# A change to a kernel

A Trainium2 kernel in raw Bass. Each change is traced through the code before it is run; then its result is given, and at the end why.

## The inputs

From the reference program:

~~~python
kernel_name = 'mk_conv_attn_hybrid_d4_conv_nchw512_r4_b388df'
~~~

The reference program's inputs, by name, type and shape:

~~~text
x: float32 [16, 128, 16, 16]
L0_conv_wq_r: float32 [128]
L0_conv_wv_r: float32 [64, 128]
L0_conv_w_up: float32 [128, 64]
L0_conv_wq_l: float32 [64, 128]
L0_conv_wv_l: float32 [64, 128]
L1_conv_W_fc: float32 [384, 128]
L1_conv_b_fc: float32 [384]
L1_conv_W_last: float32 [128, 128]
L1_conv_b_last: float32 [128]
L2_attn_Wq: float32 [128, 128]
L2_attn_Wk: float32 [128, 128]
L2_attn_Wv: float32 [128, 128]
L2_attn_Wo: float32 [128, 128]
L2_ffn_gate_weight: float32 [16, 128]
L2_ffn_w1: float32 [16, 512, 128]
L2_ffn_w2: float32 [16, 128, 512]
L3_attn_Wq: float32 [128, 128]
L3_attn_Wk: float32 [128, 128]
L3_attn_Wv: float32 [128, 128]
L3_attn_Wo: float32 [128, 128]
L3_attn_bo: float32 [128]
L3_ffn_Ws: float32 [128, 8]
L3_ffn_bs: float32 [8]
L3_ffn_W1: float32 [8, 128, 512]
L3_ffn_b1: float32 [8, 512]
L3_ffn_W2: float32 [8, 512, 128]
L3_ffn_b2: float32 [8, 128]
~~~

## The kernel

This version passes the check below. Parts that the changes do not touch are left out, as marked.

~~~python
import concourse.bass as bass
from concourse import mybir
from contextlib import ExitStack, contextmanager
FP32 = mybir.dt.float32
FP32R = mybir.dt.float32r
BF16 = mybir.dt.bfloat16
INT32 = mybir.dt.int32
UINT32 = mybir.dt.uint32
ALU = mybir.AluOpType
ACT = mybir.ActivationFunctionType
AX = mybir.AxisListType
C = 128
IMAGES, N = 16, 256
TOKENS = IMAGES * N
TILES = TOKENS // 128
H, D = 8, 16
# ... lines 17 to 19 left out
F = 512
FC = F // 128
E2, K2 = 16, 2
E3, K3 = 8, 1
GN_EPS, LN_EPS, LINEAR_EPS = 1e-5, 1e-5, 0.001
MASKED = -1e30
def slot_tiles(experts, taken):
# ... lines 27 to 47 stand in the diff
        count[0] += 1
        instruction.then_inc(sem, 1)
        engine.wait_ge(sem, count[0])
    return link
def spatial_gate(nc, x, x_in, w, xf, tokens, consts, ps):
    with stage(nc, "gate") as (sb, sem):
# ... lines 54 to 56 left out
        mean, dev, square, spread, rstd, peak, total, pooled, gate, summed, vw, halves = (
# ... lines 58 to 63 left out
        turned = sb("turned", [128, 3, 128])
# ... lines 65 to 99 left out
        with nc.Block() as block:
            @block.tensor
            def _(pe):
                for i, name in enumerate(("wv_r", "w_up", "wq_l")):
                    rows, cols = w[name].shape
# ... lines 105 to 131 left out
                nc.tensor.transpose(ps[0:C2, 4, 0:IMAGES], q_small[:], consts["ident"][0:IMAGES, 0:IMAGES])\
# ... lines 133 to 158 left out
            def _(act):
                act.wait_ge(var_ready, 1)
                nc.scalar.activation(square, dev, ACT.Sqrt).then_inc(std_ready, 1)
                for m in range(IMAGES // 2):
# ... lines 163 to 165 left out
                    for a in range(2):
                        b = 2 * m + a
                        last = nc.scalar.activation(prob[:, m % 2, a, :], ps[:, 1 + m % 2, a * N:(a + 1) * N], ACT.Exp,
                                                    bias=peak[:, b:b + 1], accum_out=total[:, b:b + 1])
                    last.then_inc(prob_ready, 1)
                act.wait_ge(small_on_pe, 2)
                nc.scalar.activation(gate, ps[:, 0, 32:32 + IMAGES], ACT.Sigmoid).then_inc(small_on_act, 1)
# ... lines 173 to 182 left out
                for m in range(IMAGES // 2 + 2):
                    if m + 1 < IMAGES // 2:
                        take_place(m + 1)
                    if 1 <= m <= IMAGES // 2:
                        act.wait_ge(out_ready, m)
                        nc.scalar.activation(xf[:, (2 * m - 2) * N:2 * m * N], out[:, (m - 1) % 2, :],
                                             ACT.Copy).then_inc(xf_ready, 1)
                    if m >= 2:
                        act.wait_ge(out_turned, m - 1)
                        nc.scalar.activation(tokens[:, 4 * m - 8:4 * m - 4, :].rearrange("p a c -> p (a c)"),
# ... lines 193 to 198 stand in the diff
                        pool.wait_ge(pooled_part, m - 1)
                    nc.gpsimd.tensor_tensor(weighted[:, m % 2], prob[:, m % 2], xn[:, 2 * m:2 * m + 2, :],
                                            ALU.mult).then_inc(weighted_ready, 1)
                for m in range(IMAGES // 2):
                    pool.wait_ge(gated_ready, m + 1)
                    if m >= 2:
                        pool.wait_ge(xf_ready, m - 1)
                        pool.wait_ge(out_turned, m - 1)
                    nc.gpsimd.tensor_tensor(out[:, m % 2, :], gated[:, m % 2].rearrange("p a n -> p (a n)"),
                                            x[:, 2 * m:2 * m + 2, :].rearrange("p b n -> p (b n)"),
                                            ALU.add).then_inc(out_ready, 1)
            @block.vector
            def _(dve):
# ... lines 212 to 215 left out
                nc.vector.tensor_copy(turned[:, 2, 0:C2], ps[:, 7, 256:256 + C2]).then_inc(weights_ready, 1)
                nc.vector.tensor_copy(wq_wide[:], w["wq_r"][:, 0:1].to_broadcast([128, 128])).then_inc(weights_ready, 1)
                for b in range(IMAGES):
                    if b % 4 == 0:
                        dve.wait_ge(x_in[b // 4], 16)
                    last = nc.vector.bn_stats(stats[:, b, :], x[:, b, :])
                last.then_inc(stats_ready, 1)
# ... lines 223 to 226 left out
                last = nc.vector.tensor_tensor(dev, even, odd, ALU.subtract)
                last.then_inc(mean_ready, 1)
# ... lines 229 to 238 left out
                nc.vector.tensor_tensor(spread, spread, square, ALU.add).then_inc(spread_ready, 1)
                dve.wait_ge(grouped, 2)
                nc.vector.tensor_scalar(dev, ps[:, 0, 0:IMAGES], 1.0 / N, GN_EPS, ALU.mult,
                                        ALU.add).then_inc(var_ready, 1)
                dve.wait_ge(std_ready, 1)
                link(nc.vector.reciprocal(rstd, square))
                for b in range(IMAGES):
                    nc.vector.tensor_scalar(xn[:, b, :], x[:, b, :], group_mean[:, b:b + 1], rstd[:, b:b + 1],
                                            ALU.subtract, ALU.mult).then_inc(xn_ready, 1)
# ... lines 248 to 296 left out
def attend(nc, xf, tokens, rows, table, weights, consts, q_bias, key_scales, v_bias, o_bias, pick, window_mask, gate,
           logits, ps):
    ident = consts["ident"]
# ... lines 300 to 303 left out
    COUNT = 2 * IMAGES
    SLOTS = 4 * COUNT
    SCORE, KEY_SCORE, PROJECT, HEADS, TURN, MISC = 0, 2, 4, 5, 6, 7
    with stage(nc, "attend") as (sb, sem):
# ... lines 308 to 371 left out
        def tiles(m):
            return (2 * (m % 2), 2 * (m % 2) + 1), m // 2
        with nc.Block() as block:
            @block.sync
            def _(sp):
                sp.wait_ge(zero_row_set, 1)
                sp.dma_start(table[0:1, :], zero_row[:]).then_inc(table_written, 16)
                for k in range(IMAGES):
                    sp.wait_ge(rows_ready, IMAGES + k + 1)
                    sp.dma_start(table[1 + N * k:1 + N * (k + 1), :].rearrange("(a p) c -> p a c", p=128),
                                 rows[:, 2 * k:2 * k + 2, :]).then_inc(table_written, 16)
                sp.wait_ge(table_written, 16 * (IMAGES + 1))
            @block.gpsimd
            def _(pool):
                nc.gpsimd.memset(zero_row[:], 0.0).then_inc(zero_row_set, 1)
                nc.gpsimd.memset(parts[:].bitcast(FP32), 0.0).then_inc(zeros_set, 1)
                nc.gpsimd.memset(vaug[:], 0.0).then_inc(zeros_set, 1)
# ... lines 389 to 394 stand in the diff
                                            o_bias[:, None, :].to_broadcast([128, 8, C]), ALU.add)\
                        .then_inc(bias_added, 1)
# ... lines 397 to 408 left out
                def normalise_rows(n):
# ... lines 410 to 415 left out
                    for a in range(2):
                        t = 2 * image(n) + a
                        last = nc.gpsimd.tensor_scalar(rows[:, t, :], tokens[:, t, :], spread[:, n % 2, a, 0:1],
                                                       rstd[:, n % 2, a:a + 1], ALU.subtract, ALU.mult)
                    last.then_inc(rows_ready, 1)
# ... lines 421 to 426 left out
            def _(pe):
# ... lines 428 to 450 left out
                def score_pairs(s):
# ... lines 452 to 462 left out
                    def by_query(i, piece):
                        n, m = s // 4, s % 4
                        groups, odd = tiles(m)
                        rows = slice(32 * groups[i], 32 * groups[i] + 32)
                        a, from_, width, at = piece
# ... lines 468 to 470 left out
                    def less_maximum(i, block):
                        n, m = t // 4, t % 4
                        groups, odd = tiles(m)
                        rows = slice(32 * groups[i], 32 * groups[i] + 32)
                        b, from_, width, at = block
# ... lines 476 to 675 left out
            def _(dve):
# ... lines 677 to 681 left out
                def take_values(n):
# ... lines 683 to 689 left out
                    for a in range(2):
                        out = vaug[:, n % 3, a, :, :, 0:16]
                        got = ps[:, PROJECT, a * 128:(a + 1) * 128].rearrange("p (r g d) -> p g r d", g=2, d=D)
                        if windowed(n):
                            last = nc.vector.tensor_copy(out, got)
                        else:
                            last = nc.vector.tensor_tensor(
                                out, got, v_bias[:].rearrange("p (r g d) -> p g r d", g=2, d=D), ALU.add)
                    last.then_inc(vaug_ready, 1)
                def maximum(s):
# ... lines 700 to 702 left out
                    last = nc.vector.tensor_reduce(out=negmax[:, s // 4 % 2, :, r:r + 2, odd].rearrange("p a r -> p r a"),
# ... lines 704 to 719 left out
                def normalise(n):
                    dve.wait_ge(heads_turned, n + 1)
                    turned = ps[:, TURN, :].rearrange("p (g a r d) -> p g a r d", g=2, a=2, r=4)
# ... lines 723 to 727 left out
                    for a in range(2):
                        nc.vector.tensor_tensor(
                            normed[:, a].rearrange("p (r g d) -> p g r d", g=2, d=D), turned[:, :, a, :, 0:16],
                            recip[:].rearrange("p (g a r) -> p g a r", g=2, a=2)[:, :, a, :, None]
                            .to_broadcast([128, 2, 4, 16]), ALU.mult).then_inc(normed_ready, 1)
                def add_out(n):
# ... lines 734 to 736 left out
                    at = tokens[:, 2 * image(n):2 * image(n) + 2, :]
                    nc.vector.tensor_tensor(at, at, ps[:, PROJECT, N:2 * N].rearrange("p (a c) -> p a c", a=2),
                                            ALU.add).then_inc(tokens_ready, 1)
                def measure_rows(n):
                    dve.wait_ge(tokens_ready, n + 1)
                    for a in range(2):
                        last = nc.vector.bn_stats(stats[:, n % 2, a, :], tokens[:, 2 * image(n) + a, :])
                    last.then_inc(stats_ready, 1)
# ... lines 745 to 747 left out
                    for a in range(2):
                        last = nc.vector.bn_aggr(spread[:, n % 2, a, :], stats[:, n % 2, a, :])
                    last.then_inc(spread_ready, 1)
# ... lines 751 to 757 left out
                for s in range(4 * (COUNT + 7)):
# ... lines 759 to 772 left out
                    if j == 3:
                        if runs(n + 1):
# ... lines 775 to 781 stand in the diff
    with stage(nc, "linear") as (sb, sem):
        full = sb("full", [128, 2, 2, N])
# ... lines 784 to 836 left out
            return 0 <= n < IMAGES
        SLOTS = range(-6, 2 * (IMAGES + 6))
# ... lines 839 to 844 stand in the diff
                                 rows[:, 2 * n:2 * n + 2, :]).then_inc(table_written, 16)
                sp.wait_ge(table_written, 16 * IMAGES)
            @block.gpsimd
            def _(pool):
                nc.gpsimd.memset(power[:], -0.5).then_inc(zeros_set, 1)
# ... lines 850 to 855 stand in the diff
                        .then_inc(added, 1)
                    pool.wait_ge(added, n + 1)
                    nc.gpsimd.tensor_tensor(out[:, n % 2], out[:, n % 2], power[:], ALU.pow).then_inc(done, 1)
                def add_bias(n):
                    pool.wait_ge(in_normed, n + 1)
                    at = tokens[:, 2 * n:2 * n + 2, :]
# ... lines 862 to 880 left out
            def _(pe):
# ... lines 882 to 1078 left out
            def _(dve):
# ... lines 1080 to 1130 left out
                def add_out(n):
# ... lines 1132 to 1134 left out
                    at = tokens[:, 2 * n:2 * n + 2, :]
# ... lines 1136 to 1160 left out
BODY = 8
# ... lines 1162 to 1171 left out
def take_turned(nc, act, xT, turned, up_done, xT_ready, ps, bank, s, r):
    act.wait_ge(turned, s + 1)
    if past(s, 4):
        act.wait_ge(up_done, s - 3)
    nc.scalar.activation(xT[:, r % 4, :], ps[:, bank + r % 2, 0:128], ACT.Copy).then_inc(xT_ready, 1)
def fetch_weights(nc, dve, weights, own, ring, tile_expert, used, own_ready, s, r):
    e = dve.value_load(tile_expert[0:1, bass.ds(s, 1)], min_val=0, max_val=weights.shape[1] - 1)
    if past(s, ring):
        dve.wait_ge(used, s - ring + 1)
# ... lines 1181 to 1188 left out
        mm = nc.tensor.matmul(ps[:, bank + r % 2, c * 128:(c + 1) * 128], own[:, r % ring, c * 128:(c + 1) * 128],
                              xT[:, r % 4, :], start=True, stop=True)
    mm.then_inc(up_done, 1)
def ordering(nc, sb, sem, experts, taken, tiles, given, bias, consts, tile_expert, source, ps, spare, weight,
             counts=None, tile_choice=None, target=None):
    CHUNK = 16
    CHUNKS = taken * TILES // CHUNK
    COUNT, TOTAL, INDEX = 0, 1, 6
# ... lines 1197 to 1200 left out
    logits = sb("logits", wide) if bias is not None else given
# ... lines 1202 to 1207 left out
    number16 = sb("number16", [128, 128], BF16)
# ... lines 1209 to 1213 left out
    place = sb("place", [128, taken, TILES])
    place_int = sb("place_int", [128, 3, taken, TILES], INT32)
    lane16 = sb("lane16", [128, taken, TILES], BF16)
    tile16 = sb("tile16", [128, taken, TILES], BF16)
    room, room_too = (kept.bitcast(BF16) for kept in spare)
# ... lines 1219 to 1225 stand in the diff
    own_expert = sb("own_expert", [128, 1])
    share = sb("share", [128, TILES])
    counts_cast = sem("counts_cast")
# ... lines 1229 to 1232 left out
    tile_hot_ready = sem("tile_hot_ready")
    own_numbers = sem("own_numbers")
    tile_numbers = sem("tile_numbers")
# ... lines 1236 to 1239 left out
    def over(ap, shape=None):
        return ap.to_broadcast(shape or wide)
    def cast_constants(pool):
        nc.gpsimd.tensor_tensor(before16[:], consts["before"][:], consts["ones"][:], ALU.subtract)
        nc.gpsimd.tensor_copy(ones16[:], consts["ones"][:])
        nc.gpsimd.tensor_copy(number16[:], consts["tile"][:])
# ... lines 1246 to 1258 stand in the diff
        flat = select[:].rearrange("p t e -> p e t")
        for bank, of in ((COUNT, before16), (TOTAL, ones16)):
            mm = nc.tensor.matmul(ps[:, bank, 0:TILES * experts].rearrange("p (e t) -> p e t", e=experts), of[:],
                                  flat, start=True, stop=True)
        mm.then_inc(counted, 1)
    def invert(pe):
        for q in range(CHUNKS):
# ... lines 1266 to 1273 stand in the diff
        act.wait_ge(gap_ready, 1)
        if taken == 2:
            nc.scalar.activation(first[:], first[:], ACT.Exp).then_inc(exp_ready, 1)
# ... lines 1277 to 1284 left out
    def choose(dve):
# ... lines 1286 to 1305 left out
        if taken == 2:
            nc.vector.tensor_tensor(select[:], chosen[0][:], chosen[1][:], ALU.add).then_inc(chosen_ready, 1)
# ... lines 1308 to 1311 left out
    def order(dve):
# ... lines 1313 to 1334 left out
        for q in range(CHUNKS):
            k, at = q // (TILES // CHUNK), q % (TILES // CHUNK) * CHUNK
# ... lines 1337 to 1340 left out
            nc.vector.tensor_tensor(tile_hot[:, q % 2], over(number16[:, None, 0:tiles], [128, CHUNK, tiles]),
                                    over(tile16[:, k, at:at + CHUNK, None], [128, CHUNK, tiles]), ALU.is_equal)\
                .then_inc(tile_hot_ready, 1)
# ... lines 1344 to 1350 stand in the diff
        link(dve, nc.vector.scalar_tensor_tensor(out=found[:, 1, :], in0=ps[:, INDEX, tiles:2 * tiles], scalar=128.0,
                                                 in1=found[:, 0, :], op0=ALU.mult, op1=ALU.add))
        nc.vector.tensor_copy(source[:], found[:, 1, :]).then_inc(source_ready, 1)
        if target is not None:
            link(dve, nc.vector.tensor_scalar(found[:, 0, :], found[:, 1, :], 0.0, 2.0 * TOKENS, ALU.is_equal,
                                              ALU.mult))
# ... lines 1357 to 1386 left out
def expert_sums(nc, table, spare, logits, w1_raw, w1T, arrived, tile_expert, weight, inverse, tile_choice, partial, consts,
                ps):
    RING = BODY
    with stage(nc, "sums") as (sb, sem):
# ... lines 1391 to 1397 left out
        turned, xT_ready, own_ready, up_done, hidden_ready, summed = (
            sem(n) for n in ("turned", "xT_ready", "own_ready", "up_done", "hidden_ready", "summed"))
        (cast_constants, number_tiles, count, invert, exponential, choose, order, weigh_choices,
         source_ready) = ordering(nc, sb, sem, E2, K2, S2, logits, None, consts, tile_expert, source, ps, spare, weight,
                                  inverse, tile_choice)
        TURN, UP, W1 = 0, 2, 2
        def inside(s):
            return not isinstance(s, int) or s < S2
        with nc.Block() as block:
# ... lines 1407 to 1413 stand in the diff
                        pool.wait_ge(turned, s - RING + 1)
                    nc.gpsimd.indirect_dma_start(
                        out=xs[:, s % RING, :], out_offset=None, in_=table[:, :],
                        in_offset=bass.IndirectOffsetOnAxis(ap=source[:, s:s + 1], axis=0))\
                        .then_inc(loaded[s % RING], 16)
            @block.tensor
            def _(pe):
                def turn_weights(experts):
                    for e in experts:
                        if e >= 4:
                            pe.wait_ge(w1_taken, e - 3)
                        for k in range(FC):
                            mm = nc.tensor.transpose(ps[:, W1 + e % 4, k * 128:(k + 1) * 128],
                                                     w1_raw[:, e * FC + k, :], consts["ident"][:])
                        mm.then_inc(w1_turned, 1)
                def turn(s, r):
                    pe.wait_ge(loaded[r], 2 * s + 16 - 2 * r)
                    if past(s, 2):
                        pe.wait_ge(xT_ready, s - 1)
                    nc.tensor.transpose(ps[:, TURN + r % 2, 0:128], xs[:, r, :], consts["ident"][:])\
                        .then_inc(turned, 1)
                pe.wait_ge(arrived, 32)
                turn_weights(range(8))
                count(pe)
                turn_weights(range(8, E2))
                invert(pe)
                pe.wait_ge(w1_taken, E2)
                turn(0, 0)
                turn(1, 1)
                def step(s, r):
                    if inside(s + 2):
                        turn(s + 2, (r + 2) % BODY)
                    multiply_up(nc, pe, own, 4, xT, own_ready, xT_ready, hidden_ready, up_done, ps, UP, s, r)
                slot_loop(pe, S2, step)
            @block.scalar
            def _(act):
                def take_weights(e):
                    act.wait_ge(w1_turned, e + 1)
                    nc.scalar.activation(w1T[:, e, :], ps[:, W1 + e % 4, :], ACT.Copy).then_inc(w1_taken, 1)
# ... lines 1453 to 1458 stand in the diff
                take(1, 1)
                def step(s, r):
                    if inside(s + 2):
                        take(s + 2, (r + 2) % BODY)
                    act.wait_ge(up_done, s + 1)
                    if past(s, 2):
                        act.wait_ge(summed, s - 1)
                    nc.scalar.activation(hidden[:, r % 2, :], ps[:, UP + r % 2, :], ACT.Silu).then_inc(hidden_ready, 1)
                slot_loop(act, S2, step)
            @block.vector
            def _(dve):
                def fetch(s, r):
                    fetch_weights(nc, dve, w1T, own, 4, tile_expert, up_done, own_ready, s, r)
                def total(s, r):
                    dve.wait_ge(hidden_ready, s + 1)
                    nc.vector.tensor_reduce(out=partial[:, bass.ds(s, 1), :].rearrange("p s c -> p (s c)"),
                                            in_=hidden[:, r % 2, :].rearrange("p (c n) -> p c n", c=FC),
                                            axis=AX.X, op=ALU.add).then_inc(summed, 1)
                choose(dve)
                order(dve)
                dve.wait_ge(w1_taken, E2)
                for s in range(3):
                    fetch(s, s)
                weigh_choices(dve)
                def step(s, r):
                    if inside(s + 3):
                        fetch(s + 3, (r + 3) % BODY)
                    if past(s, 1):
                        total(s - 1, (r - 1) % BODY)
                slot_loop(dve, S2, step)
                total(S2 - 1, BODY - 1)
def mix_means(nc, partial, tile_choice, w2, inverse, weight, tokens, consts, ps):
    PARTS = TILES * E2 // 128
    PER = 128 // E2
    with stage(nc, "mix") as (sb, sem):
# ... lines 1494 to 1498 left out
        partial_high, partial_low = sb("partial_high", [S2, F], FP32R), sb("partial_low", [S2, F], FP32R)
        choice = sb("choice", [S2, E2], FP32R)
        partial_turned, high_ready, low_ready, summed, product_done = (
            sem(n) for n in ("partial_turned", "high_ready", "low_ready", "summed", "product_done"))
        turned, weightT_ready, means_ready, means_turned, spread_ready, mixed, added, chained = (
# ... lines 1504 to 1509 stand in the diff
                    mm = nc.tensor.transpose(ps[:, 0, g * 128:(g + 1) * 128],
                                             weight[:, g * PER:(g + 1) * PER, :].rearrange("p t e -> p (t e)"),
                                             consts["ident"][:])
                mm.then_inc(turned, 1)
                for c in range(FC):
                    mm = nc.tensor.transpose(ps[0:S2, 1, c * 128:(c + 1) * 128], partial[:, :, c], consts["ident"][:])
# ... lines 1516 to 1527 left out
                nc.tensor.transpose(ps[:, 1, 0:128], means[:].rearrange("p j e -> p (j e)"),
                                    consts["ident"][:]).then_inc(means_turned, 1)
                pe.wait_ge(spread_ready, 1)
                flat = spread[:].rearrange("p j c -> p (j c)")
                for g in range(PARTS):
                    for a in range(2):
                        i = 2 * g + a
                        if i >= 4:
                            pe.wait_ge(added, i - 3)
# ... lines 1537 to 1539 left out
            def _(act):
                act.wait_ge(turned, 1)
                nc.scalar.activation(weightT[:].rearrange("p g t -> p (g t)"), ps[:, 0, :],
                                     ACT.Copy).then_inc(weightT_ready, 1)
                act.wait_ge(partial_turned, 1)
                nc.scalar.activation(partial_high[:], ps[0:S2, 1, :], ACT.Copy).then_inc(high_ready, 1)
            @block.vector
            def _(dve):
                link = link_on(dve, chained)
                dve.wait_ge(partial_turned, 1)
                nc.vector.tensor_copy(choice[:], tile_choice[0:S2, :]).then_inc(low_ready, 1)
                dve.wait_ge(high_ready, 1)
                nc.vector.tensor_tensor(partial_low[:], ps[0:S2, 1, :], partial_high[:].bitcast(FP32),
                                        ALU.subtract).then_inc(low_ready, 1)
                for e in range(E2):
                    dve.wait_ge(summed, e + 1)
                    if e >= 1:
                        dve.wait_ge(product_done, e)
                    nc.vector.scalar_tensor_tensor(out=product[:], in0=ps[:, 2 + e % 6, :], scalar=inverse[:, e:e + 1],
                                                   in1=w2[:, e, :], op0=ALU.mult, op1=ALU.mult,
                                                   accum_out=means[:, 0, e:e + 1]).then_inc(product_done, 1)
                dve.wait_ge(product_done, E2)
                nc.vector.tensor_copy(means[:, 1:PER, :], means[:, 0:1, :].to_broadcast([128, PER - 1, E2]))\
                    .then_inc(means_ready, 1)
                dve.wait_ge(means_turned, 1)
                link(nc.vector.tensor_copy(meansT[:], ps[:, 1, 0:128]))
                for j in range(PER):
                    last = nc.vector.tensor_scalar(spread[:, j, :], meansT[:], consts["part"][:, j:j + 1], None,
                                                   ALU.mult)
                last.then_inc(spread_ready, 1)
                for i in range(2 * PARTS):
                    dve.wait_ge(mixed, i + 1)
                    at = tokens[:, 4 * i:4 * i + 4, :]
# ... lines 1573 to 1579 stand in the diff
        target = sb("target", [128, S3], UINT32)
        xs = sb("xs", [128, BODY, C])
        xT = sb("xT", [128, 4, 128])
        own = sb("own", [128, BODY, experts.shape[2]])
        at_w2, at_b1, at_b2 = F, F + FC * C, F + FC * C + FC
        before = sb("before", [128, 2, F])
        hidden = sb("hidden", [128, 4, F])
        y = sb("y", [128, BODY, C])
        loaded = [sem(f"loaded{r}") for r in range(BODY)]
        stored = [sem(f"stored{r}") for r in range(BODY)]
        bias_turned, bias_ready = sem("bias_turned"), sem("bias_ready")
        turned, xT_ready, own_ready, up_done, before_ready, hidden_ready, down_done, y_ready = (
            sem(n) for n in ("turned", "xT_ready", "own_ready", "up_done", "before_ready", "hidden_ready",
                             "down_done", "y_ready"))
# ... lines 1594 to 1600 stand in the diff
            @block.gpsimd
            def _(pool):
                def gather(s):
                    if s >= BODY:
                        pool.wait_ge(turned, s - BODY + 1)
                    nc.gpsimd.indirect_dma_start(
                        out=xs[:, s % BODY, :], out_offset=None, in_=table[:, :],
# ... lines 1608 to 1614 stand in the diff
                for s in range(S3):
                    if s + AHEAD < S3:
                        gather(s + AHEAD)
                    pool.wait_ge(y_ready, s + 1)
                    nc.gpsimd.indirect_dma_start(
# ... lines 1620 to 1627 stand in the diff
                    pe.wait_ge(loaded[r], 2 * s + 16 - 2 * r)
                    if past(s, 2):
                        pe.wait_ge(xT_ready, s - 1)
                    nc.tensor.transpose(ps[:, TURN + r % 2, 0:128], xs[:, r, :], consts["ident"][:])\
                        .then_inc(turned, 1)
# ... lines 1633 to 1641 left out
                pe.wait_ge(arrived, 16 * (FC + 3))
                nc.tensor.transpose(ps[:, BIAS, 0:E3 * FC], b1_rows[:], consts["ident"][0:E3 * FC, 0:E3 * FC])\
# ... lines 1644 to 1648 left out
                def step(s, r):
                    if inside(s + 2):
                        turn(s + 2, (r + 2) % BODY)
                    multiply_up(nc, pe, own, BODY, xT, own_ready, xT_ready, before_ready, up_done, ps, UP, s, r)
                    if past(s, 2):
                        down(s - 2, (r - 2) % BODY)
# ... lines 1655 to 1665 stand in the diff
                    if inside(s + 2):
                        take(s + 2, (r + 2) % BODY)
                    act.wait_ge(before_ready, s + 1)
                    if past(s, 4):
# ... lines 1670 to 1675 stand in the diff
                    fetch_weights(nc, dve, experts, own, BODY, tile_expert, y_ready, own_ready, s, r)
                def finish(s, r):
                    dve.wait_ge(down_done, s + 1)
                    if past(s, BODY):
                        dve.wait_ge(stored[r], 2 * s - 2 * r)
                    nc.vector.tensor_tensor(y[:, r, :], ps[:, DOWN + r % 2, 0:C],
                                            own[:, r, at_b2:at_b2 + C], ALU.add).then_inc(y_ready, 1)
# ... lines 1683 to 1692 left out
                def step(s, r):
# ... lines 1694 to 1698 left out
                    nc.vector.tensor_tensor(before[:, r % 2, :].rearrange("p (c n) -> p c n", c=FC),
                                            ps[:, UP + r % 2, :].rearrange("p (c n) -> p c n", c=FC),
                                            own[:, r, at_b1:at_b2, None]
                                            .to_broadcast([128, FC, 128]), ALU.add).then_inc(before_ready, 1)
                    if past(s, 2):
                        finish(s - 2, (r - 2) % BODY)
# ... lines 1705 to 1752 stand in the diff
    with ExitStack() as ctx:
        def sb(name, shape, dt=FP32, into=ctx):
            return into.enter_context(nc.sbuf_tensor(name, shape, dt))
        def sem(name):
            return ctx.enter_context(nc.semaphore(name))
        ps = ctx.enter_context(nc.psum_tensor("ps", [128, 8, 512], FP32))
        tokens = sb("tokens", [128, TILES, C])
        xf = sb("xf", [128, TOKENS])
        rows = sb("rows", [128, TILES, C])
        spare = (xf[:], rows[:].rearrange("p t c -> p (t c)"))
        const_all = sb("const_all", [128, sum(width for width in CONSTS.values())])
        consts, at = {}, 0
# ... lines 1765 to 1769 left out
        key_scale = sb("key_scale", [128, 2, 4])
# ... lines 1771 to 1779 left out
        o_bias = sb("o_bias", [128, 2, C])
        gate2 = sb("gate2", [C, E2])
        logits2 = sb("logits2", [128, TILES, E2])
        logits3 = sb("logits3", [128, TILES, E3])
        gate3 = sb("gate3", [C, E3])
# ... lines 1785 to 1789 left out
        weight3 = sb("weight3", [128, TILES])
        inverse = sb("inverse", [128, E2])
        table = nc.dram_tensor("table", (1 + TOKENS, C), FP32, kind="Internal").ap()
        outputs = nc.dram_tensor("outputs", (TOKENS, C), FP32, kind="Internal").ap()
# ... lines 1794 to 1796 left out
        last_in = sem("last_in")
# ... lines 1798 to 1803 left out
        with ExitStack() as prep:
# ... lines 1805 to 1815 left out
            turned, copied, biased = sem("turned"), sem("copied"), sem("biased")
            with nc.Block() as block:
                @block.sync
                def _(sp):
# ... lines 1820 to 1848 left out
                def _(pe):
                    pe.wait_ge(consts_in, 16 * (1 + len(first)))
                    pe.wait_ge(raw_in, 16 * 17)
                    for t in range(3):
                        nc.tensor.transpose(ps[:, 0, t * 128:(t + 1) * 128], raw_fc[:, t, :], consts["ident"][:])
                    for i in range(4):
                        nc.tensor.transpose(ps[:, 1, i * 128:(i + 1) * 128], raw[:, i, :], consts["ident"][:])
                    nc.tensor.transpose(ps[:, 2, 0:128], raw[:, 4, :], consts["ident"][:])
                    nc.tensor.transpose(ps[:, 3, 0:E2], raw_gate[:], consts["ident"][0:E2, 0:E2]).then_inc(turned, 1)
                    pe.wait_ge(biased, 1)
                    for g in range(2):
                        nc.tensor.matmul(ps[:, 4, g:g + 1], wide_bias[:, g * 128:(g + 1) * 128],
                                         consts["ones"][0:1, 0:1], start=True, stop=True)
                    mm = nc.tensor.matmul(ps[:, 5, 0:128], consts["ones"][0:1, 0:128],
                                          fc_bias[:].rearrange("o (h t d) -> o t h d", h=H, t=3)[:, 2],
                                          start=True, stop=True)
                    mm.then_inc(turned, 1)
                @block.vector
                def _(dve):
                    dve.wait_ge(turned, 1)
# ... lines 1869 to 1879 left out
                    scale = float(D) ** -0.5
# ... lines 1881 to 1890 left out
                    dve.wait_ge(turned, 2)
# ... lines 1892 to 1895 left out
        ident = consts["ident"]
        weights = [{"qk": wqk[i], "v": wv[i], "o": wo[i]} for i in range(3)]
# ... lines 1898 to 1901 left out
        with ExitStack() as turning:
            w1T = sb("w1T", [128, E2, F], into=turning)
            expert_sums(nc, table, spare, logits2, w1_raw, w1T, experts_in, tile_expert, weight2, inverse,
                        tile_choice, partial, consts, ps)
            mix_means(nc, partial, tile_choice, w2, inverse, weight2, tokens, consts, ps)
# ... lines 1907 to 1929 stand in the diff
    row, column = np.arange(128)[:, None], np.arange(N)[None]
    by_query = [row + 128 * i - column for i in range(2)]
# ... lines 1932 to 1950 left out
def kernel(**inputs):
# ... lines 1952 to 1964 left out
    result = run_bass_kernel_spmd(nc, [arrays], core_ids=[0])
    return result.results[0]["out"]
~~~

## The check

Each version is built for the chip and then run in the instruction-level simulator with its race detector on. The run must end, and the outputs must be finite and agree with the reference within bounds. A version can fail by a data race, a semaphore race, a deadlock, NaN or inf, wrong values, a read of memory that it has not written, or a refusal by the build. The simulator fills memory that was never written with NaN and refuses most reads of bytes that still belong to an earlier tile.

## Change 1, to the kernel above

~~~diff
--- before.py
+++ after.py
@@ -27,21 +27,28 @@
     most = (TOKENS * taken + experts * 127) // 128
     return most + -most % 8
 S2, S3 = slot_tiles(E2, K2), slot_tiles(E3, K3)
+class Signals:
+    def __init__(self):
+        self.held = ExitStack()
+        self.used = []
+    def retire(self, held, used):
+        self.held.close()
+        self.held, self.used = held, used
+    def clear(self, pool):
+        for s in self.used:
+            pool.sem_clear(s)
+signals = Signals()
 @contextmanager
 def stage(nc, name):
-    taken = []
+    held, used = ExitStack(), []
     with ExitStack() as ctx:
         def sb(n, shape, dt=FP32):
             return ctx.enter_context(nc.sbuf_tensor(f"{name}_{n}", shape, dt))
         def sem(n):
-            taken.append(ctx.enter_context(nc.semaphore(f"{name}_{n}")))
-            return taken[-1]
+            used.append(held.enter_context(nc.semaphore(f"{name}_{n}")))
+            return used[-1]
         yield sb, sem
-        with nc.Block() as block:
-            @block.gpsimd
-            def _(pool):
-                for s in taken:
-                    pool.sem_clear(s)
+    signals.retire(held, used)
 def link_on(engine, sem):
     count = [0]
     def link(instruction):
@@ -193,6 +200,7 @@
                                              ps[:, 5 + m % 2, :], ACT.Copy).then_inc(tokens_ready, 1)
             @block.gpsimd
             def _(pool):
+                signals.clear(pool)
                 for m in range(IMAGES // 2):
                     pool.wait_ge(prob_ready, m + 1)
                     if m >= 2:
@@ -389,6 +397,7 @@
                 pool.wait_ge(zeros_set, 2)
                 nc.gpsimd.memset(vaug[:, :, :, :, :, 16:17], 1.0).then_inc(zeros_set, 1)
                 nc.gpsimd.memset(power[:], -0.5).then_inc(zeros_set, 1)
+                signals.clear(pool)
                 pool.wait_ge(zeros_set, 4)
                 for t in range(0, TILES, 8):
                     nc.gpsimd.tensor_tensor(tokens[:, t:t + 8, :], tokens[:, t:t + 8, :],
@@ -775,7 +784,7 @@
                             take_odd(n + 1)
                         if runs(n - 6) and windowed(n - 6):
                             take_logits(n - 6)
-def attend_linear(nc, xf, tokens, rows, table, w, consts, parity, o_bias, gate, logits, ps):
+def attend_linear(nc, xf, tokens, rows, table, load_experts, w, consts, parity, o_bias, gate, logits, ps):
     ident = consts["ident"]
     BLOCKS = [(0, 0, 256, 0), (1, 128, 128, 256)]
     SCORE, PROJECT, HEADS, TURN, MISC = 0, 4, 5, 6, 7
@@ -839,6 +848,7 @@
         with nc.Block() as block:
             @block.sync
             def _(sp):
+                load_experts(sp)
                 for n in range(IMAGES):
                     sp.wait_ge(rows_ready, n + 1)
                     sp.dma_start(table[1 + N * n:1 + N * (n + 1), :].rearrange("(a p) c -> p a c", p=128),
@@ -850,6 +860,7 @@
                 nc.gpsimd.memset(vaug[:], 0.0).then_inc(zeros_set, 1)
                 pool.wait_ge(zeros_set, 2)
                 nc.gpsimd.memset(vaug[:, :, :, :, :, 16:17], 1.0).then_inc(zeros_set, 1)
+                signals.clear(pool)
                 def root(n, from_, out, measured, added, done):
                     pool.wait_ge(measured, n + 1)
                     nc.gpsimd.tensor_scalar(out[:, n % 2], from_[:, n % 2, :, 1], LN_EPS, None, ALU.add)\
@@ -1219,7 +1230,7 @@
     lanes, tile_rows = 2 * CHUNK * 128, 2 * CHUNK * tiles
     lane_hot = room[:, 0:lanes].rearrange("p (i t n) -> p i t n", i=2, t=CHUNK)
     tile_hot = room[:, lanes:lanes + tile_rows].rearrange("p (i t n) -> p i t n", i=2, t=CHUNK)
-    numbers = room_too[:, 0:2 * tile_rows].rearrange("p (i t a n) -> p i t a n", i=2, t=CHUNK, a=2)
+    numbers = room_too[:, 0:2 * tile_rows].rearrange("p (i a t n) -> p i a t n", i=2, a=2, t=CHUNK)
     found = sb("found", [128, 2, tiles])
     past = spare[1][:, tile_rows:tile_rows + tiles * experts].rearrange("p (s e) -> p s e", e=experts)
     expert_of = sb("expert_of", [128, tiles])
@@ -1246,13 +1257,14 @@
         nc.gpsimd.memset(restart[:], 1.0).then_inc(counts_cast, 1)
         pool.wait_ge(counts_cast, 1)
         nc.gpsimd.memset(restart[:].rearrange("p (e t) -> p e t", e=experts)[:, :, 0:1], 0.0).then_inc(counts_cast, 1)
-    def number_tiles(pool):
+    def number_tiles(act):
         for q in range(CHUNKS):
             at = q % (TILES // CHUNK) * CHUNK
-            pool.wait_ge(tile_hot_ready, q + 1)
-            nc.gpsimd.tensor_tensor(numbers[:, q % 2, :, 1, :], tile_hot[:, q % 2],
-                                    over(number16[:, at:at + CHUNK, None], [128, CHUNK, tiles]), ALU.mult)\
-                .then_inc(tile_numbers, 1)
+            act.wait_ge(tile_hot_ready, q + 1)
+            for j in range(CHUNK):
+                last = nc.scalar.activation(numbers[:, q % 2, 1, j, :], tile_hot[:, q % 2, j, :], ACT.Copy,
+                                            scale=float(at + j))
+            last.then_inc(tile_numbers, 1)
     def count(pe):
         pe.wait_ge(counts_cast, 2)
         pe.wait_ge(chosen_ready, 1)
@@ -1266,8 +1278,8 @@
             pe.wait_ge(own_numbers, q + 1)
             pe.wait_ge(tile_numbers, q + 1)
             for j in range(CHUNK):
-                mm = nc.tensor.matmul(ps[:, INDEX, 0:2 * tiles], lane_hot[:, q % 2, j, :],
-                                      numbers[:, q % 2, j].rearrange("p a s -> p (a s)"),
+                mm = nc.tensor.matmul(ps[:, INDEX, 0:2 * tiles].rearrange("p (a s) -> p a s", a=2),
+                                      lane_hot[:, q % 2, j, :], numbers[:, q % 2, :, j, :],
                                       start=q == 0 and j == 0, stop=q == CHUNKS - 1 and j == CHUNK - 1)
             mm.then_inc(inverted, 1)
     def exponential(act):
@@ -1344,7 +1356,7 @@
             nc.vector.tensor_tensor(lane_hot[:, q % 2], over(number16[:, None, :], [128, CHUNK, 128]),
                                     over(lane16[:, k, at:at + CHUNK, None], [128, CHUNK, 128]), ALU.is_equal)
             dve.wait_ge(tile_hot_ready, q + 1)
-            nc.vector.tensor_scalar(numbers[:, q % 2, :, 0, :], tile_hot[:, q % 2], consts["next"][:, 0:1], None,
+            nc.vector.tensor_scalar(numbers[:, q % 2, 0], tile_hot[:, q % 2], consts["next"][:, 0:1], None,
                                     ALU.mult).then_inc(own_numbers, 1)
         dve.wait_ge(inverted, CHUNKS)
         link(dve, nc.vector.tensor_copy(found[:, 0, :], ps[:, INDEX, 0:tiles]))
@@ -1407,7 +1419,7 @@
             @block.gpsimd
             def _(pool):
                 cast_constants(pool)
-                number_tiles(pool)
+                signals.clear(pool)
                 pool.wait_ge(source_ready, 1)
                 for s in range(S2):
                     if s >= RING:
@@ -1453,6 +1465,7 @@
                 for e in range(E2):
                     take_weights(e)
                 exponential(act)
+                number_tiles(act)
                 def take(s, r):
                     take_turned(nc, act, xT, turned, up_done, xT_ready, ps, TURN, s, r)
                 take(0, 0)
@@ -1504,6 +1517,9 @@
             sem(n) for n in ("turned", "weightT_ready", "means_ready", "means_turned", "spread_ready", "mixed",
                              "added", "chained"))
         with nc.Block() as block:
+            @block.gpsimd
+            def _(pool):
+                signals.clear(pool)
             @block.tensor
             def _(pe):
                 for g in range(PARTS):
@@ -1573,7 +1589,7 @@
                     nc.vector.tensor_tensor(at, at, ps[:, 2 + i % 4, :].rearrange("p (t c) -> p t c", c=C),
                                             ALU.add).then_inc(added, 1)
 def expert_outputs(nc, table, spare, logits, logits_bias, outputs, tile_expert, weight, experts, b1_rows, arrived,
-                   consts, ps):
+                   tokens, gathered, out_dram, consts, ps):
     AHEAD = 6
     with stage(nc, "expert") as (sb, sem):
         source = sb("source", [128, S3], UINT32)
@@ -1594,7 +1610,11 @@
         (cast_constants, number_tiles, count, invert, exponential, choose, order, weigh_choices,
          source_ready) = ordering(nc, sb, sem, E3, K3, S3, logits, logits_bias, consts, tile_expert, source, ps, spare,
                                   weight, target=target)
-        TURN, UP, DOWN, BIAS = 0, 2, 4, 7
+        TURN, UP, DOWN, BIAS, LAST = 0, 2, 4, 7, 6
+        result = sb("result", [128, 4, 512])
+        read_back = [sem(f"read_back{g}") for g in range(8)]
+        written = [sem(f"written{g}") for g in range(8)]
+        added, last_turned, taken = (sem(n) for n in ("added", "last_turned", "taken"))
         def inside(s):
             return not isinstance(s, int) or s < S3
         with nc.Block() as block:
@@ -1608,7 +1628,7 @@
                         in_offset=bass.IndirectOffsetOnAxis(ap=source[:, s:s + 1], axis=0))\
                         .then_inc(loaded[s % BODY], 16)
                 cast_constants(pool)
-                number_tiles(pool)
+                signals.clear(pool)
                 pool.wait_ge(source_ready, 1)
                 for s in range(AHEAD):
                     gather(s)
@@ -1620,8 +1640,20 @@
                         out=outputs[:, :], out_offset=bass.IndirectOffsetOnAxis(ap=target[:, s:s + 1], axis=0),
                         in_=y[:, s % BODY, :], in_offset=None, bounds_check=TOKENS - 1,
                         oob_is_err=False).then_inc(stored[s % BODY], 16)
+            @block.sync
+            def _(sp):
                 for r in range(BODY):
-                    pool.wait_ge(stored[r], 16 * S3 // BODY)
+                    sp.wait_ge(stored[r], 16 * S3 // BODY)
+                for g in range(8):
+                    sp.dma_start(gathered[:, 4 * g:4 * g + 4, :],
+                                 outputs[512 * g:512 * g + 512, :].rearrange("(a p) c -> p a c", p=128))\
+                        .then_inc(read_back[g], 16)
+                for g in range(8):
+                    sp.wait_ge(taken, g + 1)
+                    sp.dma_start(out_dram[2 * g:2 * g + 2].rearrange("b c h w -> c b (h w)"),
+                                 result[:, g % 4, :].rearrange("p (b n) -> p b n", b=2)).then_inc(written[g], 16)
+                for g in range(8):
+                    sp.wait_ge(written[g], 16)
             @block.tensor
             def _(pe):
                 def turn(s, r):
@@ -1655,11 +1687,20 @@
                 slot_loop(pe, S3, step)
                 down(S3 - 2, BODY - 2)
                 down(S3 - 1, BODY - 1)
+                for g in range(8):
+                    pe.wait_ge(added, g + 1)
+                    if g >= 2:
+                        pe.wait_ge(taken, g - 1)
+                    for a in range(4):
+                        mm = nc.tensor.transpose(ps[:, LAST + g % 2, a * 128:(a + 1) * 128], tokens[:, 4 * g + a, :],
+                                                 consts["ident"][:])
+                    mm.then_inc(last_turned, 1)
             @block.scalar
             def _(act):
                 def take(s, r):
                     take_turned(nc, act, xT, turned, up_done, xT_ready, ps, TURN, s, r)
                 exponential(act)
+                number_tiles(act)
                 take(0, 0)
                 take(1, 1)
                 def step(s, r):
@@ -1670,6 +1711,11 @@
                         act.wait_ge(down_done, s - 3)
                     nc.scalar.activation(hidden[:, r % 4, :], before[:, r % 2, :], ACT.Gelu).then_inc(hidden_ready, 1)
                 slot_loop(act, S3, step)
+                for g in range(8):
+                    act.wait_ge(last_turned, g + 1)
+                    if g >= 4:
+                        act.wait_ge(written[g - 4], 16)
+                    nc.scalar.activation(result[:, g % 4, :], ps[:, LAST + g % 2, :], ACT.Copy).then_inc(taken, 1)
             @block.vector
             def _(dve):
                 def fetch(s, r):
@@ -1705,48 +1751,13 @@
                 slot_loop(dve, S3, step)
                 finish(S3 - 2, BODY - 2)
                 finish(S3 - 1, BODY - 1)
-def add_outputs(nc, outputs, weight, tokens, gathered, out_dram, consts, ps):
-    with stage(nc, "last") as (sb, sem):
-        result = sb("result", [128, 8, 512])
-        arrived = [sem(f"arrived{g}") for g in range(8)]
-        scaled, added, turned, taken, stored = (sem(n) for n in ("scaled", "added", "turned", "taken", "stored"))
-        with nc.Block() as block:
-            @block.vector
-            def _(dve):
                 for g in range(8):
-                    at = slice(4 * g, 4 * g + 4)
-                    dve.wait_ge(arrived[g], 16)
-                    nc.vector.tensor_tensor(gathered[:, at, :], gathered[:, at, :],
-                                            weight[:, at, None].to_broadcast([128, 4, C]), ALU.mult).then_inc(scaled, 1)
-                    dve.wait_ge(scaled, g + 1)
-                    nc.vector.tensor_tensor(tokens[:, at, :], tokens[:, at, :], gathered[:, at, :],
-                                            ALU.add).then_inc(added, 1)
-            @block.tensor
-            def _(pe):
-                for g in range(8):
-                    pe.wait_ge(added, g + 1)
-                    if g >= 2:
-                        pe.wait_ge(taken, g - 1)
-                    for a in range(4):
-                        mm = nc.tensor.transpose(ps[:, g % 2, a * 128:(a + 1) * 128], tokens[:, 4 * g + a, :],
-                                                 consts["ident"][:])
-                    mm.then_inc(turned, 1)
-            @block.scalar
-            def _(act):
-                for g in range(8):
-                    act.wait_ge(turned, g + 1)
-                    nc.scalar.activation(result[:, g, :], ps[:, g % 2, :], ACT.Copy).then_inc(taken, 1)
-            @block.sync
-            def _(sp):
-                for g in range(8):
-                    sp.dma_start(gathered[:, 4 * g:4 * g + 4, :],
-                                 outputs[512 * g:512 * g + 512, :].rearrange("(a p) c -> p a c", p=128))\
-                        .then_inc(arrived[g], 16)
-                for g in range(8):
-                    sp.wait_ge(taken, g + 1)
-                    sp.dma_start(out_dram[2 * g:2 * g + 2].rearrange("b c h w -> c b (h w)"),
-                                 result[:, g, :].rearrange("p (b n) -> p b n", b=2)).then_inc(stored, 16)
-                sp.wait_ge(stored, 16 * 8)
+                    dve.wait_ge(read_back[g], 16)
+                    for t in range(4 * g, 4 * g + 4):
+                        last = nc.vector.scalar_tensor_tensor(out=tokens[:, t, :], in0=gathered[:, t, :],
+                                                              scalar=weight[:, t:t + 1], in1=tokens[:, t, :],
+                                                              op0=ALU.mult, op1=ALU.add)
+                    last.then_inc(added, 1)
 CONSTS = {"ident": 128, "group": 128, "before": 128, "ones": 128, "index": E2, "row": 1, "next": 1,
           "tile": 128, "part": 128 // E2}
 def build(nc, a, out):
@@ -1907,23 +1918,20 @@
         experts2.close()
         experts3 = sb("experts3", [128, E3, F + FC * C + FC + C])
         b1_rows = sb("b1_rows", [E3 * FC, 128])
-        with nc.Block() as block:
-            @block.sync
-            def _(sp):
-                sp.dma_start(experts3[:, :, 0:F], a["L3_ffn_W1"].rearrange("e d f -> d e f")).then_inc(last_in, 16)
-                for k in range(FC):
-                    at = F + k * C
-                    sp.dma_start(experts3[:, :, at:at + C],
-                                 a["L3_ffn_W2"][:, k * 128:(k + 1) * 128, :].rearrange("e p d -> p e d"))\
-                        .then_inc(last_in, 16)
-                sp.dma_start(b1_rows[:], a["L3_ffn_b1"].rearrange("e (k p) -> (e k) p", p=128)).then_inc(last_in, 16)
-                sp.dma_start(experts3[:, :, F + FC * C + FC:],
-                             a["L3_ffn_b2"].rearrange("(o e) n -> o e n", o=1).to_broadcast([128, E3, C]))\
+        def load_experts(sp):
+            sp.dma_start(experts3[:, :, 0:F], a["L3_ffn_W1"].rearrange("e d f -> d e f")).then_inc(last_in, 16)
+            for k in range(FC):
+                at = F + k * C
+                sp.dma_start(experts3[:, :, at:at + C],
+                             a["L3_ffn_W2"][:, k * 128:(k + 1) * 128, :].rearrange("e p d -> p e d"))\
                     .then_inc(last_in, 16)
-        attend_linear(nc, xf, tokens, rows, table, weights[2], consts, key_scale[:, 1], o_bias[:, 1, :], gate3, logits3, ps)
+            sp.dma_start(b1_rows[:], a["L3_ffn_b1"].rearrange("e (k p) -> (e k) p", p=128)).then_inc(last_in, 16)
+            sp.dma_start(experts3[:, :, F + FC * C + FC:],
+                         a["L3_ffn_b2"].rearrange("(o e) n -> o e n", o=1).to_broadcast([128, E3, C]))\
+                .then_inc(last_in, 16)
+        attend_linear(nc, xf, tokens, rows, table, load_experts, weights[2], consts, key_scale[:, 1], o_bias[:, 1, :], gate3, logits3, ps)
         expert_outputs(nc, table, spare, logits3, gate3_bias, outputs, tile_expert[:, 0:S3], weight3, experts3, b1_rows,
-                       last_in, consts, ps)
-        add_outputs(nc, outputs, weight3, tokens, rows, out, consts, ps)
+                       last_in, tokens, rows, out, consts, ps)
 def constants():
     import numpy as np
     p = np.arange(128)[:, None]
~~~

### Trace

1. The diff, hunk by hunk.
   - `Signals`/`stage`: semaphores go into `held`, are cleared by `signals.clear(pool)` in the next stage, and are freed when that stage ends. The separate clearing block goes.
   - Gate, attend, linear, sums, mix and expert each gain `signals.clear(pool)`. Mix gains a gpsimd stream.
   - `attend_linear` takes `load_experts`, issued first on sync. The separate block goes.
   - `ordering`: `numbers` becomes `(i a t n)`, `number_tiles` moves from Pool to ACT, and the matmul, its output and the Vector write are re-indexed.
   - `expert_outputs`: absorbs `add_outputs`, adding `result` [128,4,512], `read_back`, `written`, `added`, `last_turned`, `taken`, and banks 6 and 7. Waits on `stored` move from Pool to sync.

2. Semaphore lifetime: can a name be reused before its clear? At the end of stage k, `retire` closes the set of k-1 and keeps that of k. During k+1, `clear` walks `used` of k, whose semaphores are still held, so k+1 received other numbers. They are freed at the end of k+1 and only k+2 or a later stage can take them, after the block holding the clear. At the first stage `used` is `[]`. In mix the clear is the whole Pool stream. The chain gate, attend, sums, mix, linear, expert has a clear in every link.

3. Can a clear meet a late increment or a wait? All waits of k sit in k's block, which ends before k+1's. DMA increments: attend ends on `sp.wait_ge(table_written, 16 * (IMAGES + 1))`, linear on `16 * IMAGES`, and the gathers' `loaded` counts are awaited by the PE. `last_in` belongs to `build`, not to a stage. The printed increments are all met. Expert's set is never cleared, but no later stage uses it.

4. `load_experts`: the DMAs are 1 + 4 + 1 + 1 = 7, and the reader waits `16 * (FC + 3)` = 112 = 7*16. `experts3` is allocated before the linear stage, hence disjoint from its tiles, and mix's block has ended when sync issues the load. Sync's table writes wait on `rows_ready` as before, so the loads hold up nothing by semaphore.

5. `numbers` layout. S2 = (8192+2032)//128 = 79, rounded to 80; S3 = 39, rounded to 40. Size: 2*2*16*tiles bf16 = 2*tile_rows, the slice taken. This is tile_rows fp32 words, where `past` begins. The Vector output `numbers[:, q % 2, 0]` is [128,16,tiles], matching `tile_hot[:, q % 2]`. The matmul's moving operand `numbers[:, q % 2, :, j, :]` is [128,2,tiles], and the output is a=2 by tiles, 160 columns at most, inside bank 6. Column half 0 is still `tile_hot` times `next` and half 1 the tile number, as `found` reads them.

6. Values from ACT: `scale=float(at + j)` replaces `number16[:, at+j]`. `number16` is compared with lane numbers over 128 columns and with tile rows from column 0, so its column c holds c. The first trip, q=0, j=0, has scale 0, and 0 times a one-hot is 0. The last `at + j` for at=16 is 31. One-hot times at most 31 is exact in bf16. SBUF in and out is legal for ScalarE.

7. Slot reuse: does ACT overwrite `numbers[q%2]` while the PE reads trip q-2? The PE needs `tile_numbers` q+1, and `last` carries that increment behind 16 activations on a strict FIFO engine. The lines by which Vector waits for `inverted` before rewriting `tile_hot` are left out, but ACT starts from the same `tile_hot_ready` q+1 that Pool used. The ACT read of `tile_hot` ends before `tile_numbers`, hence before `inverted`. The dependency has the same shape with a new engine.

8. Could the move to ACT form a cycle? Sums: ACT does 16 `take_weights`, `exponential`, `number_tiles`, then `take(0,0)`. PE does 8 turns, `count`, 8 turns, `invert`, then `turn(0,0)`. The turns wait on ACT only for `w1_taken`, served before `exponential`. `invert` needs `tile_numbers`, whose ACT work needs `tile_hot_ready` from Vector's `order`. ACT's first `take` needs a turn after `invert`. `exponential` waits on `gap_ready`; its producer's line is left out. `choose` comes before `order`, and nothing printed puts that signal after `inverted`. Expert has the same order with ACT free earlier. No cycle appears on the printed lines.

9. Read-back: sync waits `stored[r]` for 16*40/8 = 80 on each of eight, so every scatter has landed before `outputs` is read. The Trainium skill's DMA page says a full completion count means the data landed. `gathered` is `rows`, which also held `numbers` and `past`. The PE read `numbers` before `source_ready`, which precedes the first gather and so the last scatter; Vector reads `past` in `order`, before the slot steps whose `y_ready` the scatters wait for. Write after read is ordered.

10. Vector tail: g=0 waits `read_back[0]`, then four `scalar_tensor_tensor` compute gathered*weight + tokens, as the two old instructions did. All operands start at partition 0 and the scalar is [128,1]. Is `weight3` stale, written on the same engine? It is written before the slot steps; `y_ready` of later Vector work leads to `stored`, the DMA and `read_back`. That is a semaphore chain. `tokens` was last written in linear.

11. PE tail: banks `LAST + g % 2` are 6, 7. Bank 6 was INDEX, copied by Vector long before. Bank 7 was BIAS; ACT's stream, printed nearly whole, does not read it, so Vector does, before `added`. The slots use 0 to 5. At g=2 it waits `taken` 1, that is group 0 evacuated; at g=7, `taken` 6, group 5. Four 128-column transposes fill 512 columns exactly.

12. ACT and sync tails: ACT g=4 waits `written[0]`, sent by sync after `taken` 1. At g=7 it needs `written[3]`, behind `taken` 4. Sync issues the read-backs first, so nothing circles. Each output DMA has its own semaphore and all eight are awaited. No count is shared.

13. Space: `result` adds 8 KiB to the expert stage. Known there: tokens, xf, rows 48 KiB; experts3 and own 8*1156*4 = 36,992 B each; xs, xT, before, hidden, y 22 KiB; constants under 3 KiB; about 153 KiB with `result`. Weights and ordering tiles are partly left out, so the total cannot be formed, but about 55 KiB remain of 208. Semaphores: two neighbouring sets held at once, with expert adding 19 names; no printed list nears the 256 on the core, of which some are reserved.

14. Weighing: no step reached a failure. The riskiest new access is the DMA into `gathered` over the former `numbers`, closed by `sp.wait_ge(stored[r], 16 * S3 // BODY)`. What remains is the unseen producer of `gap_ready`, the space total and the two-set semaphore budget. The forecast is that the version passes.

Verdict before the run: it passes the check (chance of passing: 83 in 100).

### Result

The version passed the check. It also gave the right result on a Trainium2 chip.

## Why change 1 passed

A near version failed with a semaphore race:

~~~text
SemaphoreRace: Activation (I-12911) waits for semaphore $155 expert_written >= 16, which can be met by SP (I-12143) (incremented it to 16) and also by SP (I-12149) (incremented it to 64): on hardware the wait may pass after either.
~~~

From that version to this one:

~~~diff
--- before.py
+++ after.py
@@ -1614,5 +1614,6 @@
         result = sb("result", [128, 4, 512])
         read_back = [sem(f"read_back{g}") for g in range(8)]
-        added, last_turned, taken, written = (sem(n) for n in ("added", "last_turned", "taken", "written"))
+        written = [sem(f"written{g}") for g in range(8)]
+        added, last_turned, taken = (sem(n) for n in ("added", "last_turned", "taken"))
         def inside(s):
             return not isinstance(s, int) or s < S3
@@ -1651,6 +1652,7 @@
                     sp.wait_ge(taken, g + 1)
                     sp.dma_start(out_dram[2 * g:2 * g + 2].rearrange("b c h w -> c b (h w)"),
-                                 result[:, g % 4, :].rearrange("p (b n) -> p b n", b=2)).then_inc(written, 16)
-                sp.wait_ge(written, 16 * 8)
+                                 result[:, g % 4, :].rearrange("p (b n) -> p b n", b=2)).then_inc(written[g], 16)
+                for g in range(8):
+                    sp.wait_ge(written[g], 16)
             @block.tensor
             def _(pe):
@@ -1713,5 +1715,5 @@
                     act.wait_ge(last_turned, g + 1)
                     if g >= 4:
-                        act.wait_ge(written, 16 * (g - 3))
+                        act.wait_ge(written[g - 4], 16)
                     nc.scalar.activation(result[:, g % 4, :], ps[:, LAST + g % 2, :], ACT.Copy).then_inc(taken, 1)
             @block.vector
~~~

The place most easily broken is the reuse of `result`, which has four slots for eight groups. ACT's write for g=4 overwrites slot 0 and must know that group 0's output DMA has finished reading it.

Here `written` is a list of eight semaphores. DMA g is the only incrementer of `written[g]`, so `act.wait_ge(written[g - 4], 16)` can be met only by the DMA that read that slot.

The near version put all output DMAs on one `written` and waited for `16 * (g - 3)`. `taken` reaches 4 before ACT first waits on `written`, so SP can have four of these DMAs in flight, 64 increments in all. The message says the wait for `>= 16` can be met by SP I-12143 (to 16) and by I-12149 (to 64). These are likely the DMAs of groups 0 and 3.

The deciding rule is in the Trainium skill's DMA page: each DMA's increments arrive separately from up to 16 engines. With two DMAs in flight on one semaphore, early completions of one fill the other's count. It asks for one semaphore per slot in flight. The message reports the same hazard. What the near version would do on the chip is not run.

The trace in hindsight. The forecast was right. Step 12 decided it: "Each output DMA has its own semaphore", with g=4 on `written[0]` and g=7 on `written[3]`, "behind `taken` 4". It did not spell out that four DMAs are in flight there, which is what makes a shared count unsafe. The recounts agree: S2 = 80, S3 = 40, 80 per `stored[r]`, 7 load DMAs giving 112, 19 new semaphores, and about 153 KiB. The order of stages in step 2, the waits on `inverted` in step 7, `gap_ready` in step 8, the time `weight3` is written in step 10 and the Vector read of BIAS in step 11 rest on left-out lines. The pass settles the space, semaphore budget and `gap_ready` doubts of step 14.

To carry over. When a change shrinks a DMA source buffer to a ring and makes the refill wait on its stores, find which stores can be in flight at that wait; if one that the wait does not count is ordered neither after the wait nor after the stores that the wait counts, check that it increments another semaphore.
